# A change to a kernel

A Trainium2 kernel in raw Bass. Each change is traced through the code before it is run; then its result is given, and at the end why.

## The inputs

From the reference program:

~~~python
kernel_name = 'mk_early_fusion_d4_tok_img1024_r4_3685f7'
~~~

The reference program's inputs, by name, type and shape:

~~~text
x: float32 [16, 3, 128, 128]
txt: float32 [16, 32, 256]
L0_tok_W: float32 [256, 768]
L0_tok_b: float32 [256]
L0_attn_Wq: float32 [256, 256]
L0_attn_bq: float32 [256]
L0_attn_Wl: float32 [256, 64]
L0_attn_bl: float32 [64]
L0_attn_Wk: float32 [64, 256]
L0_attn_bk: float32 [256]
L0_attn_Wv: float32 [64, 256]
L0_attn_bv: float32 [256]
L0_attn_Wo: float32 [256, 256]
L0_attn_bo: float32 [256]
L0_ffn_router_w: float32 [256, 8]
L0_ffn_router_b: float32 [8]
L0_ffn_we_gate: float32 [8, 256, 256]
L0_ffn_we_up: float32 [8, 256, 256]
L0_ffn_we_down: float32 [8, 256, 256]
L1_attn_Wq: float32 [256, 256]
L1_attn_bq: float32 [256]
L1_attn_Wk: float32 [256, 256]
L1_attn_bk: float32 [256]
L1_attn_Wv: float32 [256, 256]
L1_attn_bv: float32 [256]
L1_attn_Wo: float32 [256, 256]
L1_attn_bo: float32 [256]
L1_attn_W1: float32 [256, 256]
L1_attn_b1: float32 [256]
L1_attn_W2: float32 [64, 256]
L1_attn_b2: float32 [64]
L1_attn_head_signatures: float32 [16, 64]
L1_ffn_w_gate: float32 [768, 256]
L1_ffn_w_up: float32 [768, 256]
L1_ffn_w_down: float32 [256, 768]
L2_attn_Wq: float32 [256, 256]
L2_attn_bq: float32 [256]
L2_attn_Wk: float32 [256, 256]
L2_attn_bk: float32 [256]
L2_attn_Wv: float32 [256, 512]
L2_attn_bv: float32 [512]
L2_attn_Wg: float32 [256, 512]
L2_attn_bg: float32 [512]
L2_attn_Wo: float32 [512, 256]
L2_attn_bo: float32 [256]
L2_ffn_Wr: float32 [8, 256]
L2_ffn_W1: float32 [8, 256, 1024]
L2_ffn_b1: float32 [8, 1024]
L2_ffn_W2: float32 [8, 1024, 256]
L2_ffn_b2: float32 [8, 256]
L3_attn_Wq: float32 [256, 256]
L3_attn_bq: float32 [256]
L3_attn_Wk: float32 [256, 256]
L3_attn_bk: float32 [256]
L3_attn_Wv: float32 [256, 256]
L3_attn_bv: float32 [256]
L3_attn_Wo: float32 [256, 256]
L3_attn_bo: float32 [256]
L3_ffn_w_router: float32 [256, 8]
L3_ffn_w1: float32 [8, 256, 1024]
L3_ffn_w2: float32 [8, 1024, 256]
L3_ffn_bias: float32 [1, 1, 256]
~~~

## The kernel

This version passes the check below. Parts that the changes do not touch are left out, as marked.

~~~python
from contextlib import ExitStack
import numpy as np
import concourse.bass as bass
from concourse import mybir
F32 = mybir.dt.float32
BF16 = mybir.dt.bfloat16
F32R = mybir.dt.float32r
U32 = mybir.dt.uint32
I32 = mybir.dt.int32
ALU = mybir.AluOpType
ACT = mybir.ActivationFunctionType
AX = mybir.AxisListType
P = 128
# ... lines 14 to 18 left out
D = 256
# ... lines 20 to 24 left out
HALF = HEADS // DK
# ... lines 26 to 28 left out
CT = TOKENS // CHUNKS
BANK = 512
WINDOW = 64
EXPERTS = 8
CAPACITY = 2 * TOKENS // EXPERTS
CR = CAPACITY // P
# ... lines 35 to 45 left out
HIDDEN = 1024
HK = HIDDEN // P
# ... lines 48 to 68 left out
BIAS, BIAS_COLS = _columns([
    ("q0", DK), ("k0", DK), ("q1", DK), ("k1", DK), ("o1", DK), ("t1", DK),
    ("q2", DK), ("k2", DK), ("q3", DK), ("k3", DK), ("b1", HK), ("b2", DK)])
# ... lines 72 to 80 left out
        self.sem = ctx.enter_context(nc.semaphore(name))
        self.before = 0
# ... lines 83 to 85 left out
    def value(self, turn, k):
        return turn * self.per + (self.before + k)
    def close(self, total):
        self.before += total
class Core:
    def __init__(self, nc, ctx):
# ... lines 92 to 130 left out
        self.hid_ready = Signal(nc, ctx, "hid_ready")
        self.out_ready = Signal(nc, ctx, "out_ready")
        self.part_made = Signal(nc, ctx, "part_made")
# ... lines 134 to 156 left out
        self.w2_split = Signal(nc, ctx, "w2_split")
# ... lines 158 to 194 left out
        self.o_copied = Signal(nc, ctx, "place_o_copied")
# ... lines 196 to 198 left out
def col(core, name, rows=P):
# ... lines 200 to 205 left out
def bias(core, name, m, rows=P):
# ... lines 207 to 220 left out
def product(nc, out, lhs, rhs, start, stop):
    nc.tensor.matmul(out, lhs[0], rhs[0], start=start, stop=False)
    nc.tensor.matmul(out, lhs[0], rhs[1], start=False, stop=False)
    return nc.tensor.matmul(out, lhs[1], rhs[0], start=False, stop=stop)
# ... lines 225 to 253 left out
def boundary(nc, core, first=None, final=None, kept=None, ahead=(), rows_to=None, made=None, by_place=False, added=False):
# ... lines 255 to 265 left out
    with nc.Block() as block:
        @block.tensor
        def _(pe):
# ... lines 269 to 281 left out
            for i in range(IMAGES if made is None and first is None and not added else 0):
# ... lines 283 to 297 left out
        def _(dve):
# ... lines 299 to 304 left out
            for i in range(0, IMAGES if made is not None else 0, 4):
                dve.wait_ge(core.made_in[i // 4].sem, 32)
                nc.vector.tensor_tensor(made[:, 0, i:i + 4, :], made[:, 0, i:i + 4, :], made[:, 1, i:i + 4, :], ALU.add)
                dve.drain()
                nc.vector.tensor_tensor(h[:, i:i + 4, :], h[:, i:i + 4, :], made[:, 0, i:i + 4, :], ALU.add)
# ... lines 310 to 317 left out
            for i in range(IMAGES if made is None and not added else 0):
                if first is not None:
                    dve.wait_ge(core.back_ready.sem, core.back_ready.value(0, i // 2 + 1))
                    half = slice(i % 2 * PATCHES, (i % 2 + 1) * PATCHES)
# ... lines 322 to 347 left out
            nc.vector.reciprocal(core.var[:, 2, :], core.var[:, 1, :])
# ... lines 349 to 376 left out
        if final is None:
            @block.sync
            def _(sp):
                if made is not None:
# ... lines 381 to 395 left out
    if made is None and not added:
# ... lines 397 to 404 left out
def retention(nc, core, ctx):
    S = core
    R = SEQ
    HV = 2 * HD
    DV = HEADS * HV
    OK = DV // P
    G = CT // R
    UNITS = DK * IMAGES
    PER = UNITS // CHUNKS
# ... lines 414 to 416 left out
    def sb(name, shape, dt=F32):
        return ctx.enter_context(nc.sbuf_tensor(f"{name}2", shape, dt))
# ... lines 419 to 431 left out
    oT = S.yT[:, 0, :].rearrange("p (k t) -> p k t", k=OK)
    centre = sb("centre", [P, DK * HEADS])
    ps = S.ps
# ... lines 435 to 438 left out
    ring = [4, 7]
# ... lines 440 to 458 left out
    used = (S.projected, S.part_ready, S.turned_ready, S.move_ready, S.stat_ready, S.wide_ready, S.vals_ready, S.zeros_ready,
            S.pads_ready, S.scored, S.weights_ready, S.sums_ready, S.shifted, S.gate_shifted, S.peak_ready, S.exp_ready,
            S.norm_ready, S.g_ready, S.silu_ready, S.gate_exp, S.o_copied)
# ... lines 462 to 465 left out
    def bank(job):
        return ps[:, ring[place_of[job] % len(ring)] if job in place_of else head_bank[job[:2]], :]
    def done(eng, signal, count):
        eng.wait_ge(signal.sem, signal.value(0, count))
    def let_go(eng, job):
        if job in place_of:
            eng.sem_inc(S.bank_free[place_of[job] % len(ring)].sem, 1)
    def tokens(c):
        return slice(c * CT, (c + 1) * CT)
    def image(u):
        i = u % PER // DK
        return slice(i * R, (i + 1) * R)
    with nc.Block() as block:
        @block.tensor
        def _(pe):
            def claim(job):
                name, m, c = job
                if job in place_of:
                    j, n = place_of[job], len(ring)
# ... lines 485 to 524 left out
            def out_rows(job):
                _, half, c = job
                claim(job)
                done(pe, S.o_copied, G * c + 2 * (half + 1))
                wo = weight(core, "o2", OK)
                for b in range(2):
                    i = 2 * half + b
                    for k in range(OK):
                        last = nc.tensor.matmul(bank(job)[0:R, b * D:(b + 1) * D], oT[:, k, i * R:(i + 1) * R], wo[:, k, :],
                                                start=k == 0, stop=k == OK - 1)
                last.then_inc(S.projected.sem, 1)
            def unit_scores(u):
# ... lines 537 to 544 left out
                for b in range(2):
                    half = slice(b * (P // 2), (b + 1) * (P // 2))
                    last = nc.tensor.matmul(scores[u % 2][0:R, b, :, :], stat[half, c % 2, m, image(u)],
                                            wide[half, c % 2, m, :, image(u)], start=True, stop=True)
# ... lines 549 to 577 left out
        def _(dve):
# ... lines 579 to 647 left out
            def normalise(i):
                done(dve, rooted, i + 1)
                nc.vector.reciprocal(mom[:, 4, :], mom[:, 3, :])
# ... lines 651 to 704 left out
        def _(act):
# ... lines 706 to 715 left out
            def take_back(job):
                _, i, c = job
                done(act, S.projected, number[job] + 1)
                nc.scalar.activation(oT[:, :, i * R:(i + 1) * R], bank(job)[:, 0:OK * R].rearrange("p (t r) -> p t r", r=R),
                                     ACT.Copy).then_inc(S.o_copied.sem, 1)
# ... lines 721 to 775 left out
            nc.gpsimd.memset(ones, 1.0)
            pool.drain()
            pool.sem_inc(S.zeros_ready.sem, 1)
            for i in range(IMAGES):
                done(pool, S.norm_ready, i + 1)
                if i % G == 0:
                    done(pool, S.silu_ready, i // G + 1)
                if i >= 2:
                    done(pool, S.projected, number["back", (i - 2) % G, (i - 2) // G] + 1)
                nc.gpsimd.tensor_tensor(scaled[:, i % 2], norm[:, i % 2].rearrange("p n d -> p (n d)"), silu[:, i // G % 2, i % G, :],
                                        ALU.mult).then_inc(gated.sem, 1)
    S.projected.close(len(head_jobs) + len(loop_jobs))
    raw_taken.close(2 * DK * CHUNKS)
    swap_taken.close(2 * DK * CHUNKS)
    for s in (q_turned, k_turned, S.silu_ready):
        s.close(CHUNKS)
    q_wide.close(DK * CHUNKS)
    for s in (S.zeros_ready, S.pads_ready):
        s.close(1)
    for s in (S.scored, S.weights_ready, S.sums_ready, sums_copied):
        s.close(UNITS)
    for s in (S.vals_ready, S.g_ready, squared, spread_ready, rooted, S.norm_ready, gated, S.o_copied):
        s.close(IMAGES)
    for b in range(len(ring)):
        S.bank_free[b].close(len(range(b, len(loop_jobs), len(ring))))
def image_attention(nc, core, ctx, layer):
    S = core
    R = SEQ
    softmax = layer == 0
    UNITS = DK * IMAGES
    PER = UNITS // CHUNKS
    LAG = 2
    WB = 3
    def sb(name, shape, dt=F32):
        return ctx.enter_context(nc.sbuf_tensor(f"{name}{layer}", shape, dt))
    stat = sb("stat", [P, 2, DK, CT])
    wide = sb("wide", [P, 2, DK, QUAD, CT])
    vals = sb("vals", [R, 2, CT // R, HEADS // 2, 4, HD])
    units_of = sb("ones_padded", [R, 4, HD])
    weights = sb("weights", [R, WB, HALF, R])
    recip = sb("recip", [P, R])
    oT = sb("oT", [P, 2, DK, CT])
    shifts = sb("move_shifts", [P, DK, QUAD])
    if softmax:
        probs = sb("probs", [R, 2, HALF, R])
        peak = sb("peak", [R, 2, HALF])
        latT = sb("latT", [LATENT, CT])
    else:
        soft = sb("soft", [P, 2, 4, DK, CT])
    ps = S.ps
    ident = col(core, "ident")
# ... lines 827 to 834 stand in the diff
        next_at = {0: [("lat", 0)], 1: [("q", 0)], 2: [("k", 0)], 3: [("k", 1)], 5: [("q", 1)], 6: [("v", 0)], 7: [("v", 1)]}
    else:
        next_at = {0: [("q", 0), ("q", 1)], 1: [("k", 0), ("k", 1)], 6: [("v", 0)], 7: [("v", 1)]}
    out_at = (0, 4) if softmax else (0, 7)
    by_step = {}
    for c in range(CHUNKS):
        for at in range(PER):
            found = [("out", half, c - 1) for half in range(2) if c >= 1 and at == out_at[half]]
            if c + 1 < CHUNKS:
                found += [(name, m, c + 1) for name, m in next_at.get(at, ())]
            by_step[c * PER + at] = found
    by_step[UNITS - 1].append(("out", 0, CHUNKS - 1))
    by_step[UNITS] = [("out", 1, CHUNKS - 1)]
    head_jobs = [(name, m, 0) for name, m in inputs]
    loop_jobs = [job for s in range(UNITS + 1) for job in by_step[s]]
    number = {job: j for j, job in enumerate(head_jobs + loop_jobs)}
    place_of = {job: j for j, job in enumerate(loop_jobs)}
    head_bank = {("lat", 0): 7, ("q", 0): 0, ("q", 1): 1, ("k", 0): 2, ("k", 1): 3, ("v", 0): 4, ("v", 1): 5}
    used = (S.projected, S.queries_ready, S.keys_ready, S.hidden_ready, S.rows_ready, S.pads_ready, S.zeros_ready,
            S.scored, S.shifted, S.exponent, S.rows_turned, S.expanded, S.valued, S.o_copied, S.soft_ready, S.part_ready)
    for s in used + tuple(S.bank_free):
        s.turns(0)
    def bank(job):
        return ps[:, ring[place_of[job] % len(ring)] if job in place_of else head_bank[job[:2]], :]
    def done(eng, signal, count):
        eng.wait_ge(signal.sem, signal.value(0, count))
    def let_go(eng, job):
        if job in place_of:
            eng.sem_inc(S.bank_free[place_of[job] % len(ring)].sem, 1)
    def tokens(c):
        return slice(c * CT, (c + 1) * CT)
    def image(u):
        i = u % PER // DK
        return slice(i * R, (i + 1) * R)
    with nc.Block() as block:
        @block.tensor
        def _(pe):
            def claim(job):
                if job in place_of:
                    j, n = place_of[job], len(ring)
                    if j >= n:
                        done(pe, S.bank_free[j % n], j // n)
                    elif j >= 1:
                        done(pe, S.rows_ready, DK)
            def project(job):
                name, m, c = job
                claim(job)
                if layer == 0 and name == "k":
                    done(pe, S.hidden_ready, c + 1)
                    at = LAT["k0"][0] + m * P
                    last = nc.tensor.matmul(bank(job)[:, 0:CT], S.lat[:, at:at + P], latT[:, :], start=True, stop=True)
# ... lines 886 to 892 left out
            def out_rows(job):
                _, half, c = job
                claim(job)
                done(pe, S.o_copied, PER * c + 4 * (half + 1))
                for b in range(2):
                    i = 2 * half + b
                    for k in range(DK):
                        last = nc.tensor.matmul(bank(job)[0:R, b * D:(b + 1) * D], oT[:, c % 2, k, i * R:(i + 1) * R],
                                                weight(core, f"o{layer}", DK)[:, k, :], start=k == 0, stop=k == DK - 1)
                last.then_inc(S.projected.sem, 1)
            def value_rows(job):
                _, half, c = job
                claim(job)
                if layer == 0:
                    done(pe, S.hidden_ready, c + 1)
                at = LAT["v0"][0]
                for b in range(2):
                    i = 2 * half + b
                    for k in range(1 if layer == 0 else DK):
                        if layer == 0:
                            lhs, rhs = latT[:, i * R:(i + 1) * R], S.lat[:, at:at + D]
                        else:
                            lhs, rhs = S.xT[:, k, c * CT + i * R:c * CT + (i + 1) * R], weight(core, "v3", DK)[:, k, :]
                        last = nc.tensor.matmul(bank(job)[0:R, b * D:(b + 1) * D], lhs, rhs, start=k == 0,
                                                stop=k == (0 if layer == 0 else DK - 1))
                last.then_inc(S.projected.sem, 1)
            def unit_scores(u):
                c, m = u // PER, u % DK
                if u % PER == 0:
                    done(pe, S.queries_ready, DK * (c + 1) if softmax else c + 1)
                    done(pe, S.keys_ready, DK * (c + 1) if softmax else c + 1)
                if u >= 2:
                    done(pe, S.shifted, u - 1)
                for b in range(2):
                    half = slice(b * (P // 2), (b + 1) * (P // 2))
                    last = nc.tensor.matmul(scores[u % 2][0:R, b, :, :], stat[half, c % 2, m, image(u)],
                                            wide[half, c % 2, m, :, image(u)], start=True, stop=True)
                last.then_inc(S.scored.sem, 1)
            def unit_turn(u):
                done(pe, S.exponent, u + 1)
                if u == 0:
                    done(pe, S.rows_ready, DK)
                else:
                    done(pe, S.expanded, u)
                for n in range(HALF):
                    last = nc.tensor.transpose(turned[0:R, n // 4, n % 4, :], probs[:, u % 2, n, :], ident[0:R, 0:R])
                last.then_inc(S.rows_turned.sem, 1)
            def unit_values(u):
                c, m, i = u // PER, u % DK, u % PER // DK
                done(pe, S.expanded if softmax else S.shifted, u + 1)
                if u == 0:
# ... lines 944 to 956 stand in the diff
                for job in by_step[step]:
                    {"v": value_rows, "out": out_rows}.get(job[0], project)(job)
            pe.wait_ge(S.weights_in.sem, 96)
            if layer > 0:
                pe.wait_ge(S.last_in.sem, 32)
            for job in head_jobs:
                (value_rows if job[0] == "v" else project)(job)
            for s in range(UNITS + LAG):
                if s < UNITS:
                    unit_scores(s)
                if softmax and 1 <= s <= UNITS:
                    unit_turn(s - 1)
                if s < UNITS:
                    fill(s)
                if s >= LAG:
                    unit_values(s - LAG)
            fill(UNITS)
        @block.vector
        def _(dve):
            def value_bias(job):
                _, half, c = job
                done(dve, S.projected, number[job] + 1)
                if c >= 2:
                    done(dve, S.valued, PER * (c - 1))
                pairs = lambda ap: ap.rearrange("p (a q d) -> p a q d", q=2, d=HD)
                for b in range(2):
                    nc.vector.tensor_tensor(vals[:, c % 2, 2 * half + b, :, 0:4:3, :], pairs(bank(job)[0:R, b * D:(b + 1) * D]),
                                            pairs(row(core, f"v{layer}", R)), ALU.add)
                dve.drain()
                dve.sem_inc(S.rows_ready.sem, 1)
                let_go(dve, job)
            def add_rows(job):
                _, half, c = job
                done(dve, S.projected, number[job] + 1)
                images = range(4 * c + 2 * half, 4 * c + 2 * half + 2)
                for b, i in enumerate(images):
                    nc.vector.tensor_tensor(S.h[:, i, :], bank(job)[0:R, b * D:(b + 1) * D], S.h[:, i, :], ALU.add)
                dve.drain()
                let_go(dve, job)
                for i in images:
                    nc.vector.bn_stats(S.stats[:, i, :], S.h[:, i, :])
                dve.drain()
                for i in images:
                    nc.vector.bn_aggr(S.moments[:, i, :], S.stats[:, i, :])
            def unit_peak(u):
                src = scores[u % 2][0:R]
                done(dve, S.scored, u + 1)
                pk = peak[:, u % 2, :].rearrange("p (b n) -> p b n", b=2)
                nc.vector.tensor_reduce(pk, src, AX.X, ALU.max)
                dve.drain()
                if u >= 2:
                    done(dve, S.rows_turned, u - 1)
                nc.vector.tensor_tensor(probs[:, u % 2].rearrange("p (b n) r -> p b n r", b=2), src,
                                        pk.unsqueeze(3).broadcast_to([R, 2, 4, R]), ALU.subtract)
                dve.drain()
                dve.sem_inc(S.shifted.sem, 1)
            def unit_mask(u):
                done(dve, S.scored, u + 1)
                if u >= WB:
                    done(dve, S.valued, u - WB + 1)
                at = SEQC["causal"][0]
                mask = S.seqc[:, at:at + SEQ].unsqueeze(1).unsqueeze(1).broadcast_to([SEQ, 2, 4, SEQ])
                nc.vector.tensor_tensor(weights[:, u % WB].rearrange("p (b n) r -> p b n r", b=2), scores[u % 2][0:R], mask, ALU.mult)
                dve.drain()
                dve.sem_inc(S.shifted.sem, 1)
            def unit_scale(u):
                c, m = u // PER, u % DK
# ... lines 1024 to 1032 stand in the diff
                if step == 0:
                    done(dve, S.hidden_ready, 2 * c + n + 1)
                    nc.vector.scalar_tensor_tensor(e, x, -1.0, x, ALU.mult, ALU.min).then_inc(S.soft_ready.sem, 1)
                elif step == 1:
                    done(dve, S.part_ready, 4 * c + n + 1)
                    nc.vector.tensor_scalar(w, e, 1.0, None, ALU.add).then_inc(S.soft_ready.sem, 1)
                else:
                    done(dve, S.part_ready, 4 * c + 2 + n + 1)
                    nc.vector.scalar_tensor_tensor(e, w, 1.0, e, ALU.subtract, ALU.subtract)
                    nc.vector.scalar_tensor_tensor(x, x, 0.0, ln, ALU.max, ALU.add)
                    dve.drain()
                    if n == 0:
                        nc.vector.tensor_tensor(x, x, e, ALU.subtract).then_inc(S.soft_ready.sem, 1)
                    else:
                        if c >= 2:
                            done(dve, S.scored, PER * (c - 1))
                        nc.vector.tensor_tensor(stat[:, c % 2], x, e, ALU.subtract).then_inc(S.queries_ready.sem, 1)
            dve.wait_ge(S.weights_in.sem, 96)
            if layer > 0:
                dve.wait_ge(S.last_in.sem, 32)
            else:
                for m in range(DK):
                    nc.vector.tensor_scalar(shifts[:, m, :], headmask, bias(core, "k0", m), None, ALU.mult)
                dve.drain()
                dve.sem_inc(S.pads_ready.sem, 1)
            nc.vector.tensor_tensor(S.h[:, :, :], S.h[:, :, :], row(core, f"o{layer}", R).unsqueeze(1).broadcast_to([R, IMAGES, D]),
                                    ALU.add)
            if not softmax:
                for step in range(3):
                    for n in (0, 1):
                        softplus(0, n, step)
            for half in range(2):
                value_bias(("v", half, 0))
            for s in range(UNITS + LAG + 1):
                if s >= LAG + 1:
                    unit_scale(s - LAG - 1)
                if s < UNITS:
                    (unit_peak if softmax else unit_mask)(s)
                    for job in by_step[s]:
                        if job[0] == "v":
                            value_bias(job)
                        elif job[0] == "out":
                            add_rows(job)
                    c, at = divmod(s, PER)
                    if not softmax and c + 1 < CHUNKS:
                        for n, step in {1: [(0, 0)], 2: [(1, 0)], 3: [(0, 1)], 4: [(1, 1)], 5: [(0, 2)], 6: [(1, 2)]}.get(at, ()):
                            softplus(c + 1, n, step)
            for job in by_step[UNITS]:
                add_rows(job)
        @block.scalar
        def _(act):
# ... lines 1084 to 1150 left out
            if softmax:
# ... lines 1152 to 1155 left out
            if not softmax:
# ... lines 1157 to 1159 left out
            for s in range(UNITS + 1):
                if softmax:
# ... lines 1162 to 1166 left out
                if s < UNITS:
                    for job in by_step[s]:
                        evict(job)
                    if not softmax and c + 1 < CHUNKS:
# ... lines 1171 to 1184 left out
    for s in (S.scored, S.shifted, S.valued, S.o_copied):
        s.close(UNITS)
    if softmax:
# ... lines 1188 to 1199 left out
    for b in range(len(ring)):
        S.bank_free[b].close(len(range(b, len(loop_jobs), len(ring))))
def place_attention(nc, core, ctx):
    S = core
    S.far = ctx.enter_context(nc.sbuf_tensor("far", [8, 5 * P], BF16))
# ... lines 1205 to 1209 left out
    PER = GROUPS // CHUNKS3
    def sb(name, shape, dt=F32):
        return ctx.enter_context(nc.sbuf_tensor(name, shape, dt))
# ... lines 1213 to 1228 left out
    ps = S.ps
# ... lines 1230 to 1232 left out
    made = ps[:, 6, 0:2 * P].rearrange("p (m t) -> p m t", m=DK)
# ... lines 1234 to 1240 left out
    oT = S.xT
# ... lines 1242 to 1252 left out
    for s in (S.flat_ready, S.flat_copied, S.projected, S.queries_ready, S.keys_ready, S.hidden_ready, S.signed_ready, S.rows_ready,
              S.pads_ready, S.zeros_ready, S.scored, S.shifted, S.exponent, S.rows_turned,
              S.expanded, S.valued, S.o_copied, S.gate_shifted, S.gate_exp, S.sig_made, *S.bank_free):
# ... lines 1256 to 1260 left out
    def tokens(n):
        return slice(n * P, (n + 1) * P)
    def natural(ap):
        return ap.rearrange("p (m b j) -> p b m j", m=DK, b=2)
    with nc.Block() as block:
        @block.tensor
        def _(pe):
# ... lines 1268 to 1271 left out
            def project(job):
# ... lines 1273 to 1275 left out
                src = oT if name == "out" else S.xT
                if name == "out":
                    pe.wait_ge(S.o_copied.sem, S.o_copied.value(0, PER * (c + 1)))
# ... lines 1279 to 1304 left out
            def group_scores(n):
# ... lines 1306 to 1313 left out
                for m in range(DK):
                    for g in range(G):
                        for b in range(2):
                            half = slice(b * (P // 2), (b + 1) * (P // 2))
# ... lines 1318 to 1322 left out
            def group_values(n):
# ... lines 1324 to 1327 left out
                if n >= 1:
                    pe.wait_ge(S.o_copied.sem, S.o_copied.value(0, n))
                for m in range(DK):
                    for odd in range(2):
                        for a in range(HALF // 2):
                            lhs = vals[:, c % 2, n % PER, m * HALF // 2 + a, 2 * odd:2 * odd + 2, :].rearrange("p c d -> p (c d)")
                            b, j = divmod(2 * a + odd, QUAD)
                            last = nc.tensor.matmul(made[W * a:W * a + W, m, :], lhs, weights[:, r, b * HALF + m * QUAD + j, :],
# ... lines 1336 to 1364 left out
        def _(dve):
# ... lines 1366 to 1397 left out
            def gate_norm(c):
# ... lines 1399 to 1401 left out
                nc.vector.reciprocal(gsum[:, 0, :], gsum[:, 1, :])
# ... lines 1403 to 1416 left out
            def normalise(n):
# ... lines 1418 to 1421 left out
                nc.vector.reciprocal(share[:, :], total[:, :])
# ... lines 1423 to 1464 left out
        def _(act):
# ... lines 1466 to 1509 left out
            def expand(n):
# ... lines 1511 to 1514 left out
                for g in range(G):
                    part = slice(g * W, (g + 1) * W)
                    last = nc.scalar.activation(weights[part, r, :, part], turned[part, r], ACT.Copy)
                last.then_inc(S.expanded.sem, 1)
            def copy_out(n):
                act.wait_ge(S.valued.sem, S.valued.value(0, n + 1))
                nc.scalar.activation(oT[:, :, tokens(n)], made, ACT.Copy).then_inc(S.o_copied.sem, 1)
# ... lines 1522 to 1560 left out
    for s in (S.scored, S.shifted, S.exponent, S.rows_turned, S.expanded, S.valued, S.o_copied):
# ... lines 1562 to 1567 left out
def router(nc, core, ctx, layer, scratch, lists=None):
    S = core
    shape = [SEQ, IMAGES, EXPERTS]
    def sb(name, shape):
        return ctx.enter_context(nc.sbuf_tensor(f"{name}{layer}", shape, F32))
# ... lines 1573 to 1576 left out
    before = sb("before", [SEQ, IMAGES, EXPERTS])
# ... lines 1578 to 1583 left out
    ps = core.ps
# ... lines 1585 to 1592 left out
    if layer == 3:
        COLS = CR * EXPERTS
# ... lines 1595 to 1657 left out
    def final_bias(half):
        part = slice(half * IMAGES // 2, (half + 1) * IMAGES // 2)
        return nc.vector.tensor_tensor(S.h[:, part, :], S.h[:, part, :],
                                       row(core, "b3", SEQ).unsqueeze(1).broadcast_to([SEQ, IMAGES // 2, D]), ALU.add)
    def choices(dve):
# ... lines 1663 to 1688 left out
        nc.vector.reciprocal(top[:, 2, :], top[:, 1, :])
# ... lines 1690 to 1807 left out
def gelu_expert(nc, core, ctx, weights, scratch):
    S = core
    JOBS = HK // 2
    W1 = DK * HIDDEN
    def sb(name, shape, dt=F32):
        return ctx.enter_context(nc.sbuf_tensor(name, shape, dt))
    prepare, (flat_logits, turned_logits), turned_shares, choices, exponents, shares_out, end = router(nc, core, ctx, 2, scratch)
    PIECE = 2 * P
    share = sb("expert_share", [P, TOKENS])
    w1_parts = sb("w1_halves2", [P, 2, DK, HIDDEN], F32R)
    w2_parts = sb("w2_halves2", [P, 2, HK, D], F32R)
    x_parts = sb("x_halves2", [P, 2, DK, CT], F32R)
    act_out = sb("gelu_out2", [P, 2, 2, CT])
    hid = sb("hidden_halves2", [P, 2, HK, CT], F32R)
    w1 = weights[:, 0:W1].rearrange("p (k n) -> p k n", k=DK)
    w2 = weights[:, W1:W1 + HK * D].rearrange("p (k n) -> p k n", k=HK)
    ps = core.ps
    for s in (S.slot_ready, S.hid_ready, S.gelu_ready, S.out_ready, S.part_made, S.w_in[0], S.w_in[1], S.x_ready, S.w1_split,
              S.w2_split):
# ... lines 1827 to 1830 left out
    def tokens(t):
        return slice(t * CT, (t + 1) * CT)
    with nc.Block() as block:
# ... lines 1834 to 1838 left out
        def _(pe):
            def hidden(t):
                pe.wait_ge(x_split.sem, x_split.value(0, t + 1))
                for j in range(JOBS):
# ... lines 1843 to 1847 left out
                    for w in range(2):
                        at = (2 * j + w) * P
                        for k in range(DK):
                            last = product(nc, ps[:, 2 * (n % 2) + w, 0:CT], (w1_parts[:, 0, k, at:at + P], w1_parts[:, 1, k, at:at + P]),
                                           (x_parts[:, 0, k, :], x_parts[:, 1, k, :]), k == 0, k == DK - 1)
                    last.then_inc(S.slot_ready.sem, 1)
            def down(t):
                if t >= 2:
                    pe.wait_ge(S.part_made.sem, S.part_made.value(0, t - 1))
                for m in range(DK):
                    for k in range(HK):
                        cols = slice(m * P, (m + 1) * P)
                        if m == 0 and k % 2 == 0:
                            pe.wait_ge(S.hid_ready.sem, S.hid_ready.value(0, t * JOBS + k // 2 + 1))
                            if t == 0:
                                pe.wait_ge(S.w2_split.sem, S.w2_split.value(0, k // 2 + 1))
                        last = product(nc, ps[:, 4 + 2 * (t % 2) + m, 0:CT], (w2_parts[:, 0, k, cols], w2_parts[:, 1, k, cols]),
                                       (hid[:, 0, k, :], hid[:, 1, k, :]), k == 0, k == HK - 1)
                last.then_inc(S.out_ready.sem, 1)
# ... lines 1867 to 1869 left out
            down(0)
            turned_shares(pe)
            for t in range(1, CHUNKS):
# ... lines 1873 to 1875 left out
                down(t)
        @block.scalar
        def _(act):
# ... lines 1879 to 1882 left out
            def high_w1(j):
                cols = slice(j * PIECE, (j + 1) * PIECE)
                nc.scalar.activation(w1_parts[:, 0, :, cols], w1[:, :, cols], ACT.Copy).then_inc(w1_high.sem, 1)
            def high_w2(j):
                nc.scalar.activation(w2_parts[:, 0, 2 * j:2 * j + 2], w2[:, 2 * j:2 * j + 2], ACT.Copy).then_inc(w2_high.sem, 1)
            def gelu(t):
                for j in range(JOBS):
                    n = t * JOBS + j
                    act.wait_ge(S.slot_ready.sem, S.slot_ready.value(0, n + 1))
                    if n >= 2:
                        act.wait_ge(S.hid_ready.sem, S.hid_ready.value(0, n - 1))
# ... lines 1894 to 1913 left out
        def _(dve):
# ... lines 1915 to 1918 left out
            def low_w1(j):
                dve.wait_ge(w1_high.sem, w1_high.value(0, j + 1))
                cols = slice(j * PIECE, (j + 1) * PIECE)
                nc.vector.tensor_tensor(w1_parts[:, 1, :, cols], w1[:, :, cols], w1_parts[:, 0, :, cols].bitcast(F32),
                                        ALU.subtract).then_inc(S.w1_split.sem, 1)
            def low_w2(j):
                dve.wait_ge(w2_high.sem, w2_high.value(0, j + 1))
                part = slice(2 * j, 2 * j + 2)
                nc.vector.tensor_tensor(w2_parts[:, 1, part], w2[:, part], w2_parts[:, 0, part].bitcast(F32),
                                        ALU.subtract).then_inc(S.w2_split.sem, 1)
            def split_hidden(t):
                for j in range(JOBS):
                    n = t * JOBS + j
                    dve.wait_ge(S.gelu_ready.sem, S.gelu_ready.value(0, n + 1))
                    if j == 0 and t >= 1:
                        dve.wait_ge(S.out_ready.sem, S.out_ready.value(0, t))
                    part = hid[:, :, 2 * j:2 * j + 2, :]
                    nc.vector.tensor_copy(part[:, 0], act_out[:, n % 2])
                    dve.drain()
                    nc.vector.tensor_tensor(part[:, 1], act_out[:, n % 2], part[:, 0].bitcast(F32), ALU.subtract
                                            ).then_inc(S.hid_ready.sem, 1)
                    if t == 0:
                        low_w2(j)
            def outputs(t):
                dve.wait_ge(S.out_ready.sem, S.out_ready.value(0, t + 1))
# ... lines 1944 to 1949 left out
                dve.sem_inc(S.part_made.sem, 1)
# ... lines 1951 to 1964 left out
    for s in (S.slot_ready, S.hid_ready, S.gelu_ready):
        s.close(CHUNKS * JOBS)
    for s in (S.out_ready, S.part_made, x_high, x_split):
        s.close(CHUNKS)
    for s in (w1_high, w2_high, S.w1_split, S.w2_split):
# ... lines 1970 to 1972 left out
def sparse_experts(nc, core, ctx, dram, rows, made, later):
    S = core
# ... lines 1975 to 1980 left out
    def sb(name, shape, dt=F32):
        return ctx.enter_context(nc.sbuf_tensor(name, shape, dt))
# ... lines 1983 to 1985 left out
    logit, work, cand, first, second, chosen, before = [small[:, n] for n in range(7)]
# ... lines 1987 to 2015 left out
    ps = core.ps
# ... lines 2017 to 2031 left out
    with nc.Block() as block:
# ... lines 2033 to 2039 left out
        def _(pe):
# ... lines 2041 to 2056 left out
            def down(t, e):
                pe.wait_ge(S.hidden_high.sem, t + 1)
                if t >= 2:
                    pe.wait_ge(S.rows_scaled.sem, t - 1)
                elif t == 1:
                    pe.wait_ge(S.list_ready.sem, 2)
                for k in range(DK):
                    a = 2 * DK * D + k * D
                    w = raw[:, bass.ds(e, 1), a:a + D].rearrange("p o n -> p (o n)")
                    last = nc.tensor.matmul(y_ps[t % 2], hp[:, t % 2, k, :], w, start=k == 0, stop=k == DK - 1)
                last.then_inc(S.rows_down.sem, 1)
# ... lines 2068 to 2100 left out
            for t in range(TILES + 2):
# ... lines 2102 to 2107 left out
                if t >= 2:
                    down(t - 2, experts.pop(t - 2))
# ... lines 2110 to 2143 left out
        def _(dve):
# ... lines 2145 to 2221 left out
            nc.vector.reciprocal(share[:, 0, :], top[:, 4, :])
# ... lines 2223 to 2290 left out
        def _(pool):
# ... lines 2292 to 2297 left out
            def scatter(t):
                pool.wait_ge(S.rows_scaled.sem, t + 1)
                pool.indirect_dma_start(out=made[:, :], out_offset=bass.IndirectOffsetOnAxis(ap=target[:, t:t + 1], axis=0),
# ... lines 2301 to 2317 left out
def capacity_experts(nc, core, ctx, dram, rows_dram, final):
    S = core
    W1, W2 = DK * HIDDEN, HK * D
    JOBS = HK // 2
    def sb(name, shape, dt=F32):
        return ctx.enter_context(nc.sbuf_tensor(name, shape, dt))
    TABLE = CR * EXPERTS
    source = ctx.enter_context(nc.sbuf_tensor("row_source", [P, TABLE], U32))
    target = ctx.enter_context(nc.sbuf_tensor("row_target", [P, TABLE], U32))
    listed = sb("row_listed", [P, 2, TABLE])
    prepare, logits_of, _, choices, exponents, listed_shares, end = router(nc, core, ctx, 3, None, (source, target, listed))
    raw = [sb("w1_raw", [P, W1]), sb("w2_raw", [P, W2])]
    halves = [sb("w1_parts", [P, 2, W1], F32R), sb("w2_parts", [P, 2, W2], F32R)]
    rows = S.yT[:, :, :].rearrange("p m t -> p (m t)")[:, 3 * TOKENS // 2:3 * TOKENS // 2 + CR * D].rearrange("p (r d) -> p r d", d=D)
    rowsT = sb("rows_turned", [P, 2, DK, CAPACITY], F32R)
    act_out = sb("gelu_out", [P, 2, 2, CAPACITY])
    hid = sb("hidden_parts", [P, 2, HK, CAPACITY], F32R)
    y = sb("rows_made", [P, 2, CR, D])
    ps = core.ps
    ident = col(core, "ident")
    for s, n in ((S.w_in[0], 16), (S.w_in[1], 16), (S.xb_in, 16 * CR), (S.xb_turned, DK), (S.xb_ready, DK),
                 (S.w1_split, 1), (S.w2_split, 1), (S.slot_ready, JOBS), (S.gelu_ready, JOBS),
                 (S.high_ready, JOBS), (S.hid_ready, JOBS), (S.out_ready, CR), (S.part_made, CR), (S.y_out, 16 * CR)):
        s.turns(n)
    split = [S.w1_split, S.w2_split]
    with nc.Block() as block:
        @block.sync
        def _(sp):
            def load_weights(e, n):
                sp.wait_ge(split[n].sem, split[n].value(e, 0))
                at = n * W1
                sp.dma_start(raw[n][:, :], dram[e, :, at:at + (W1, W2)[n]]).then_inc(S.w_in[n].sem, 16)
            load_weights(0, 0)
            load_weights(0, 1)
            sp.wait_ge(S.h_ready.sem, S.h_ready.value(0, 1))
            sp.dma_start(final.rearrange("(i s) d -> s i d", s=SEQ), S.h[:, :, :]).then_inc(S.stored.sem, 16)
            for e in range(1, EXPERTS):
                load_weights(e, 0)
                load_weights(e, 1)
            sp.wait_ge(S.stored.sem, 16)
            sp.wait_ge(S.y_out.sem, S.y_out.value(EXPERTS - 1, 16 * CR))
        @block.tensor
        def _(pe):
            w1 = halves[0][:, :, :].rearrange("p h (k n) -> p h k n", k=DK)
            w2 = halves[1][:, :, :].rearrange("p h (k n) -> p h k n", k=HK)
            def transposes(e, k):
                pe.wait_ge(S.xb_in.sem, S.xb_in.value(e, 16 * CR))
                pe.wait_ge(S.xb_ready.sem, S.xb_ready.value(e, k))
                for r in range(CR):
                    last = nc.tensor.transpose(ps[:, 7, r * P:(r + 1) * P], rows[:, r, k * P:(k + 1) * P], ident)
                last.then_inc(S.xb_turned.sem, 1)
            def hidden(e):
                pe.wait_ge(S.xb_ready.sem, S.xb_ready.value(e, DK))
                pe.wait_ge(S.w1_split.sem, S.w1_split.value(e, 1))
                for j in range(JOBS):
                    pe.wait_ge(S.high_ready.sem, S.high_ready.value(e, j - 1))
                    for w in range(2):
                        at = (2 * j + w) * P
                        for k in range(DK):
# ... lines 2377 to 2382 stand in the diff
                for k in range(HK):
                    if more and k % (HK // DK) == 0:
                        transposes(e + 1, k // (HK // DK))
                    if k % 2 == 0:
                        pe.wait_ge(S.hid_ready.sem, S.hid_ready.value(e, k // 2 + 1))
                    for r in range(CR):
                        cols = slice(r * P, (r + 1) * P)
                        last = product(nc, ps[:, 4 + r, 0:D], (hid[:, 0, k, cols], hid[:, 1, k, cols]),
                                       (w2[:, 0, k, :], w2[:, 1, k, :]), k == 0, k == HK - 1)
                        if k == HK - 1:
                            last.then_inc(S.out_ready.sem, 1)
            logits_of(pe)
            for k in range(DK):
# ... lines 2396 to 2402 stand in the diff
                act.wait_ge(S.slot_ready.sem, S.slot_ready.value(e, j + 1))
                src = ps[:, 2 * (j % 2):2 * (j % 2) + 2, 0:CAPACITY]
                act.wait_ge(S.hid_ready.sem, S.hid_ready.value(e, j - 1))
                nc.scalar.activation(act_out[:, j % 2], src, ACT.Gelu_apprx_tanh).then_inc(S.gelu_ready.sem, 1)
                if j == 0:
                    act.wait_ge(S.out_ready.sem, S.out_ready.value(e, 0))
                nc.scalar.activation(hid[:, 0, 2 * j:2 * j + 2, :], src, ACT.Gelu_apprx_tanh).then_inc(S.high_ready.sem, 1)
            exponents(act)
            load_table(nc, core, ACT.Gelu_apprx_tanh)
            for e in range(EXPERTS):
                for j in range(JOBS):
                    job(e, j)
        @block.vector
        def _(dve):
            def split_weights(e, n):
                dve.wait_ge(S.w_in[n].sem, S.w_in[n].value(e, 16))
                used = (S.slot_ready, S.out_ready)[n]
                dve.wait_ge(used.sem, used.value(e, 0))
                nc.vector.tensor_copy(halves[n][:, 0, :], raw[n][:, :])
                dve.drain()
                nc.vector.tensor_tensor(halves[n][:, 1, :], raw[n][:, :], halves[n][:, 0, :].bitcast(F32),
                                        ALU.subtract).then_inc(split[n].sem, 1)
            def turn_rows(e):
                dve.wait_ge(S.slot_ready.sem, S.slot_ready.value(e, 0))
                for k in range(DK):
                    dve.wait_ge(S.xb_turned.sem, S.xb_turned.value(e, k + 1))
                    nc.vector.tensor_copy(rowsT[:, 0, k, :], ps[:, 7, 0:CAPACITY])
                    dve.drain()
                    nc.vector.tensor_tensor(rowsT[:, 1, k, :], ps[:, 7, 0:CAPACITY], rowsT[:, 0, k, :].bitcast(F32),
                                            ALU.subtract).then_inc(S.xb_ready.sem, 1)
            def jobs(e):
                for j in range(JOBS):
                    dve.wait_ge(S.gelu_ready.sem, S.gelu_ready.value(e, j + 1))
                    dve.wait_ge(S.high_ready.sem, S.high_ready.value(e, j + 1))
                    nc.vector.tensor_tensor(hid[:, 1, 2 * j:2 * j + 2, :], act_out[:, j % 2],
                                            hid[:, 0, 2 * j:2 * j + 2, :].bitcast(F32), ALU.subtract).then_inc(S.hid_ready.sem, 1)
                    if j == 0:
                        split_weights(e, 1)
            def outputs(e):
                if e >= 2:
                    dve.wait_ge(S.y_out.sem, S.y_out.value(e - 2, 16 * CR))
                for r in range(CR):
                    dve.wait_ge(S.out_ready.sem, S.out_ready.value(e, r + 1))
                    t = e * CR + r
                    nc.vector.tensor_scalar(y[:, e % 2, r, :], ps[:, 4 + r, 0:D], listed[:, 1, t:t + 1], None,
                                            ALU.mult).then_inc(S.part_made.sem, 1)
            prepare(dve)
            choices(dve)
            split_weights(0, 0)
            listed_shares(dve)
            turn_rows(0)
# ... lines 2454 to 2460 left out
        def _(pool):
            def gather(e):
                pool.wait_ge(S.xb_turned.sem, S.xb_turned.value(e, 0))
                for r in range(CR):
                    t = e * CR + r
# ... lines 2466 to 2468 left out
            def scatter(e):
                if e >= 1:
                    pool.wait_ge(S.y_out.sem, S.y_out.value(e, 0))
                for r in range(CR):
                    t = e * CR + r
                    pool.wait_ge(S.part_made.sem, S.part_made.value(e, r + 1))
# ... lines 2475 to 2487 left out
    for s in (S.w_in[0], S.w_in[1], S.xb_in, S.xb_turned, S.xb_ready, S.w1_split, S.w2_split, S.slot_ready,
              S.gelu_ready, S.high_ready, S.hid_ready, S.out_ready, S.part_made, S.y_out):
        s.close(s.per * EXPERTS)
    S.rows_kept.close(64)
def block_weights(nc, core, dve, i, part):
    S = core
# ... lines 2494 to 2500 left out
    elif part == 1:
        nc.vector.tensor_scalar(sizes[:, 0, :], sizes[:, 0, :], 1.0 / WMAX, MIN_SCALE, ALU.mult, ALU.max)
        dve.drain()
        nc.vector.reciprocal(sizes[:, 1, :], sizes[:, 0, :])
# ... lines 2505 to 2511 left out
def quantised(nc, core, ctx):
    S = core
    def sb(name, shape):
        return ctx.enter_context(nc.sbuf_tensor(name, shape, F32))
# ... lines 2516 to 2526 left out
    ps = core.ps
# ... lines 2528 to 2573 left out
    with nc.Block() as block:
# ... lines 2575 to 2676 left out
        def _(dve):
            def scale_of(n, src, unit=None):
# ... lines 2679 to 2688 left out
                nc.vector.reciprocal(scales[:, n, 3:4], scales[:, n, 2:3])
# ... lines 2690 to 2697 left out
            def lows(n):
                dve.wait_ge(S.copied.sem, S.copied.value(0, n + 1))
                for (q, count, out), (_, _, below) in zip(turned_parts(n, 0), turned_parts(n, 1)):
                    cols = slice(q * P, (q + count) * P)
                    last = nc.vector.tensor_tensor(below, like(bank(("turn", n))[:, cols], out), out.bitcast(F32), ALU.subtract)
# ... lines 2703 to 2795 left out
def build(nc, dram, out, stop=99):
    with ExitStack() as ctx:
        core = Core(nc, ctx)
        def sb(name, shape, dt=F32):
            return ctx.enter_context(nc.sbuf_tensor(name, shape, dt))
        core.h = sb("h", [SEQ, IMAGES, D])
        core.xT = sb("xT", [P, DK, TOKENS])
        core.yT = sb("yT", [P, DK, TOKENS])
        core.xn = sb("xn", [SEQ, 4, D])
        core.con = sb("con", [P, CON_COLS])
        core.bias = sb("bias_cols", [P, BIAS_COLS])
        core.rows = sb("bias_rows", [P, ROW_COLS])
        core.seqc = sb("seq_consts", [SEQ, SEQC_COLS])
        core.far_in = sb("far_in", [8, 5 * P])
        core.att = sb("att_w", [P, FIRST])
        core.lat = sb("latent_w", [LATENT, LAT_COLS])
        core.lbias = sb("latent_bias", [LATENT, 2])
        core.spare = sb("spare", [P, 1])
        core.stats = sb("stats", [SEQ, IMAGES, 6])
        core.moments = sb("moments", [SEQ, IMAGES, 2])
        core.var = sb("var", [SEQ, 6, IMAGES])
        core.ps = ctx.enter_context(nc.psum_tensor("ps", [P, 8, BANK], F32))
        core.bank_free = [Signal(nc, ctx, f"bank{n}_free") for n in range(4)]
        core.patches_in = [Signal(nc, ctx, f"patches{k}_in") for k in range(PK)]
        core.slot_free = [Signal(nc, ctx, "slot0_free"), Signal(nc, ctx, "slot1_free")]
        core.made_in = [Signal(nc, ctx, f"made{n}_in") for n in range(4)]
        core.expert_in = [Signal(nc, ctx, f"expert{n}_in") for n in range(2)]
        core.x_in = [Signal(nc, ctx, f"x{n}_in") for n in range(4)]
        core.rows_sent = [Signal(nc, ctx, f"rows{n}_sent") for n in range(4)]
        core.w_in = [Signal(nc, ctx, "weights0_in"), Signal(nc, ctx, "weights1_in")]
        core.leads = [(core.slot_free[0], 1), (core.slot_free[1], 1), (core.xc_free, 1), (core.turned_free, 1),
                      (core.sums_free, 1), (core.oturn_free, 1),
                      (core.hid_ready, 2), (core.out_ready, 2), (core.part_made, 2),
                      (core.high_ready, 2), (core.w1_split, 1), (core.w2_split, 1), (core.xb_turned, 1),
                      (core.xb_ready, 1), (core.oturn_ready, 1), (core.scaled_ready, 1)]
        run_stages(nc, core, dram, out, stop)
def run_stages(nc, core, dram, out, stop):
# ... lines 2833 to 2839 left out
        boundary(nc, core, first=(tok, patches, shift), final=None if stop else final)
# ... lines 2841 to 2855 left out
    last = stop > len(stages)
# ... lines 2857 to 2859 left out
    for n, stage in enumerate(todo):
# ... lines 2861 to 2864 left out
        rows_to = kept = made = None
        if n + 1 < len(todo):
# ... lines 2867 to 2879 left out
            elif n == 1:
                made = early.enter_context(nc.sbuf_tensor("rows_back", [SEQ, 2, IMAGES, D], F32))
                for i in range(0, IMAGES, 4):
                    for k in range(2):
                        at = k * TOKENS + i * SEQ
                        ahead.append((made[:, k, i:i + 4, :], dram["made0"][at:at + 4 * SEQ, :].rearrange("(i s) d -> s i d", s=SEQ),
# ... lines 2886 to 2890 left out
            elif n == 4:
                core.expert = early.enter_context(nc.sbuf_tensor("expert_w", [P, DK * HIDDEN + HK * D], F32))
# ... lines 2893 to 2895 left out
        boundary(nc, core, final=final if n == len(stages) - 1 else None, ahead=ahead, kept=kept, rows_to=rows_to, made=made,
# ... lines 2897 to 2903 left out
        boundary(nc, core, kept=kept, rows_to=dram["rows0"].rearrange("(i s) d -> s i d", s=SEQ), added=True)
# ... lines 2905 to 3009 left out
~~~

## The check

Each version is built for the chip and then run in the instruction-level simulator with its race detector on. The run must end, and the outputs must be finite and agree with the reference within bounds. A version can fail by a data race, a semaphore race, a deadlock, NaN or inf, wrong values, a read of memory that it has not written, or a refusal by the build. The simulator fills memory that was never written with NaN and refuses most reads of bytes that still belong to an earlier tile.

## Change 1, to the kernel above

~~~diff
--- before.py
+++ after.py
@@ -827,8 +827,9 @@
     headmask = col(core, "heads")
     scores = [ps[:, 2 * s:2 * s + 2, 0:4 * R].rearrange("p b (n r) -> p b n r", r=R) for s in range(2)]
     turned = ps[:, 4:6, 0:4 * R].rearrange("p b (n r) -> p b n r", r=R)
-    made = ps[:, 6, 0:2 * R].rearrange("p (v r) -> p v r", v=2)
-    ring = [7] if softmax else [7, 4, 5]
+    MADE = 1 if softmax else 2
+    made = [ps[:, 6 - b, 0:2 * R].rearrange("p (v r) -> p v r", v=2) for b in range(MADE)]
+    ring = [7] if softmax else [7, 4]
     inputs = [("lat", 0)] if softmax else []
     inputs += [("q", 0), ("q", 1), ("k", 0), ("k", 1), ("v", 0), ("v", 1)]
     if softmax:
@@ -944,13 +945,13 @@
                     done(pe, S.zeros_ready, 1)
                 if u % PER == 0:
                     done(pe, S.rows_ready, DK * (c + 1))
-                if u >= 1:
-                    done(pe, S.o_copied, u)
+                if u >= MADE:
+                    done(pe, S.o_copied, u - MADE + 1)
                 for v in range(2):
                     for odd in range(2):
                         for a in range(HALF // 2):
                             lhs = (vals[:, c % 2, i, m * HALF // 2 + a], units_of)[v][:, 2 * odd:2 * odd + 2, :]
-                            last = nc.tensor.matmul(made[32 * a:32 * a + 32, v, :], lhs.rearrange("p c d -> p (c d)"),
+                            last = nc.tensor.matmul(made[u % MADE][32 * a:32 * a + 32, v, :], lhs.rearrange("p c d -> p (c d)"),
                                                     weights[:, u % WB, 2 * a + odd, :], start=odd == 0, stop=odd == 1)
                 last.then_inc(S.valued.sem, 1)
             def fill(step):
@@ -1024,9 +1025,9 @@
                 done(dve, S.valued, u + 1)
                 if u % PER == 0 and c >= 2:
                     done(dve, S.projected, number["out", 1, c - 2] + 1)
-                nc.vector.reciprocal(recip[:, :], made[:, 1, :])
-                dve.drain()
-                nc.vector.tensor_tensor(oT[:, c % 2, m, image(u)], made[:, 0, :], recip[:, :], ALU.mult).then_inc(S.o_copied.sem, 1)
+                nc.vector.reciprocal(recip[:, :], made[u % MADE][:, 1, :])
+                dve.drain()
+                nc.vector.tensor_tensor(oT[:, c % 2, m, image(u)], made[u % MADE][:, 0, :], recip[:, :], ALU.mult).then_inc(S.o_copied.sem, 1)
                 dve.drain()
             def softplus(c, n, step):
                 x, e, w, ln = (soft[:, n, a, :, :] for a in range(4))
@@ -2377,6 +2378,17 @@
                             last = product(nc, ps[:, 2 * (j % 2) + w, 0:CAPACITY], (w1[:, 0, k, at:at + P], w1[:, 1, k, at:at + P]),
                                            (rowsT[:, 0, k, :], rowsT[:, 1, k, :]), k == 0, k == DK - 1)
                     last.then_inc(S.slot_ready.sem, 1)
+            def last_down(e):
+                pe.wait_ge(S.w2_split.sem, S.w2_split.value(e, 1))
+                pe.wait_ge(S.part_made.sem, S.part_made.value(e, 0))
+                for r in range(CR):
+                    cols = slice(r * P, (r + 1) * P)
+                    for k in range(HK):
+                        if r == 0 and k % 2 == 0:
+                            pe.wait_ge(S.hid_ready.sem, S.hid_ready.value(e, k // 2 + 1))
+                        last = product(nc, ps[:, 4 + r, 0:D], (hid[:, 0, k, cols], hid[:, 1, k, cols]),
+                                       (w2[:, 0, k, :], w2[:, 1, k, :]), k == 0, k == HK - 1)
+                    last.then_inc(S.out_ready.sem, 1)
             def down(e, more):
                 pe.wait_ge(S.w2_split.sem, S.w2_split.value(e, 1))
                 pe.wait_ge(S.part_made.sem, S.part_made.value(e, 0))
@@ -2396,7 +2408,10 @@
                 transposes(0, k)
             for e in range(EXPERTS):
                 hidden(e)
-                down(e, e < EXPERTS - 1)
+                if e < EXPERTS - 1:
+                    down(e, True)
+                else:
+                    last_down(e)
         @block.scalar
         def _(act):
             def job(e, j):
~~~

### Trace

1. The hunks, in order.
 - Hunk 1 (`image_attention`): `made` becomes a list, one view on bank 6 for softmax and two views on banks 6 and 5 otherwise. The non-softmax ring goes from `[7, 4, 5]` to `[7, 4]`.
 - Hunk 2 (`unit_values`): the `o_copied` wait starts at `u >= MADE` with value `u - MADE + 1`, and the matmul writes `made[u % MADE]`.
 - Hunk 3 (`unit_scale`): the reciprocal and the multiply read `made[u % MADE]`.
 - Hunk 4 (`capacity_experts`): a new `last_down`, with r outside and k inside, on banks 4 and 5; it touches `w2_split`, `part_made`, `hid_ready`, `out_ready`.
 - Hunk 5: expert 7 calls `last_down`; experts 0 to 6 call `down(e, True)`.

2. Sizes. `D` is 256 and DK is 2. The four `made_in` signals over `range(0, IMAGES, 4)` give 16 images. Jobs use `2 * half + b`, so a chunk has 4 images, PER = 8, CHUNKS = 4 and UNITS = 32. `made` is cut with `2 * R` columns for R = 64, 128 fp32, well inside a 2 KiB bank.

3. Softmax layer. MADE = 1, so `6 - b` gives bank 6 only, `u >= 1` waits for `o_copied` u, and `u % 1` is 0. The ring is still `[7]`. This layer emits what it emitted before, and `turned` on banks 4 and 5 meets nothing new.

4. Who else holds bank 5 in the other layer? `scores` holds banks 0 to 3. `turned` is written only by `unit_turn`, which runs under `if softmax`. The ring no longer contains 5. What remains is `head_bank`, where `("v", 1)` is 5: `value_rows` writes it before the loop and `value_bias(("v", 1, 0))` reads it. Unit 1 is the first to write `made[1]`, with no `o_copied` wait. Does anything put it after that read? Unit 0 ran `done(pe, S.rows_ready, DK * (c + 1))`, that is 2, and the second increment follows `dve.drain()` after the bank 5 read. The tensor queue has passed that wait before unit 1.

5. Reuse of the two `made` banks.
 - Unit 2 writes bank 6 and waits for `o_copied` 1, raised by the multiply of `unit_scale(0)`. The reciprocal before it is drained, so both reads of bank 6 are finished.
 - Unit 3 waits for 2, and its bank 5 readers were in `unit_scale(1)`.
 - Unit 17 waits for 16, from `unit_scale(15)`, an odd unit.
 - Unit 31 waits for 30, from `unit_scale(29)`, also odd.
 The bank being written is always the one that the unit two back has released, while the Vector engine may be reading the other bank. The PSUM page of the Trainium skill counts a collision by bank and quadrant, so writing 5 beside a read of 6 is clean.

6. Accumulation in one bank. Each `a` writes partitions `32 * a` to `32 * a + 32`, its own quadrant. For v = 0, odd 0 starts and odd 1 adds. Only afterwards does v = 1 start in that quadrant, when nothing is open. All 128 partitions of both v columns are written before `valued` rises, so `unit_scale` reads no stale bytes. `unit_scale(u)` waits `valued` u + 1, and its index matches the writer's.

7. Other buffers keyed to the looser wait. `unit_values` may now run one unit ahead of `unit_scale`. It reads `weights[:, u % WB]`, which `unit_mask(u)` overwrites only after `valued` u - 2, and `vals[:, c % 2]`, which `value_bias` rewrites only after `valued` PER * (c - 1). Neither guard rested on `o_copied`. `recip` is written and read on the Vector queue with a drain between and another after the multiply.

8. The ring of two: job numbers. Step 0: q0 is 0, q1 is 1. Step 1: k0 is 2, k1 is 3. Step 6: v0 is 4. Step 7: v1 is 5. Step 8: out0 is 6, q0 is 7, q1 is 8. Step 9: 9 and 10. Step 14: 11. Step 15: out1 is 12, v1 is 13. Even jobs take bank 7, odd jobs bank 4.
 - Job 0 takes bank 7, which holds no head job here since `inputs` has no "lat".
 - Job 1 takes bank 4, the home of head v0, and waits `rows_ready` 2 through `elif j >= 1`.
 - Job 2 waits `bank_free[0]` 1 and job 3 waits `bank_free[1]` 1.
 Each bank's next release can come only after its next claim, so no other increment can fill a count, although two engines release. `close` uses `len(ring)`, so the totals follow.

9. Does a two-bank ring deadlock? The tight place is step 8, where job 8 needs job 6 released in the same step.
 - Job 6 needs bank 7 released by job 4, which `value_bias` does at Vector step 6, and `o_copied` 4 from `unit_scale(3)` at Vector step 6.
 - Job 8 waits for `add_rows` of job 6 at Vector step 8. Before it, `unit_scale(5)` needs `valued` 6, issued at tensor step 7. `unit_mask(8)` needs `scored` 9, issued ahead of `fill(8)`, and `valued` 6.
 Nothing there needs a later tensor instruction, so the Vector engine gets through.
 At step 9, jobs 9 and 10 wait for the evictions of jobs 7 and 8 at the Scalar engine's step 8. Much of `evict` is left out, so its inner waits cannot be read; the softplus chain for chunk 1 it might wait on ends at Vector step 6.

10. Later trips. At step 15, job 13 needs job 11, released at Vector step 14, where `value_bias` waits `valued` 8, reached at tensor step 9. Step 16 repeats step 8 with jobs 14 to 16. At step 31, jobs 23 and 24 are out1(2) and out0(3); job 24 waits `o_copied` 28, from `unit_scale(27)` at Vector step 30, whose `valued` 28 comes from tensor step 29. Job 25, in `fill(32)`, follows job 23's release at Vector step 31 and waits `o_copied` 32, from `unit_scale(31)` at Vector step 34, whose `valued` 32 came from tensor step 33. Every wait looks backwards.

11. `last_down(7)`: CAPACITY is 256, CR = 2, HK = 8. It opens with the same `w2_split` and `part_made` waits as `down`. For r = 0, k = 0, 2, 4, 6 wait `hid_ready` 1 to 4 of turn 7. For r = 1 all eight slices are already covered. `hid[:, 0]` is covered too, as `jobs` waits `high_ready` before the increment of `hid_ready`. The chain in bank 4 starts at k = 0, r = 0 and stops at k = 7; bank 5 follows.

12. Does the earlier `out_ready` hurt? It rises once per r, two in all, as `close(s.per * EXPERTS)` expects. `outputs(7)` reads bank `4 + r` after count r + 1, so bank 4 is read while bank 5 is written: different banks, complete chain. Scatters wait `part_made` per r. `w2` is the view defined in the tensor body, and expert 7 has no transposes to lose, because `more` was already false.

13. Weighing. No SBUF is added, and no operand changes engine or memory kind. The riskiest new access is unit 1's write of bank 5, closed by `done(pe, S.rows_ready, DK * (c + 1))` at unit 0. The remaining doubt is the unseen Scalar evictions under the shorter ring. The forecast is that the version passes.

Verdict before the run: it passes the check (chance of passing: 91 in 100).

### Result

The version passed the check. It also gave the right result on a Trainium2 chip.

## Why change 1 passed

A near version failed with a data race:

~~~text
PsumBankConflict: PSUM bank conflict (core 0): PE WRITE(ps) and the earlier DVE READ(ps) both use PSUM bank 6, partitions 0-31, and nothing orders them: the earlier instruction is DVE instruction #85 and engine PE is only synchronized with DVE instructions through #83.
Prior Instruction I-1595 : DVE TensorTensor out=[dt.float32@oT0_set:[[1536, 128], [1, 96]]] in=[dt.float32@ps_set+3072:[[4096, 128], [1, 96]], dt.float32@recip0_set:[[96, 128], [1, 96]]] op=AluOpType.mult  update:S[place_o_copied]++1
[cut]
~~~

From that version to this one:

~~~diff
--- before.py
+++ after.py
@@ -828,6 +828,7 @@
     scores = [ps[:, 2 * s:2 * s + 2, 0:4 * R].rearrange("p b (n r) -> p b n r", r=R) for s in range(2)]
     turned = ps[:, 4:6, 0:4 * R].rearrange("p b (n r) -> p b n r", r=R)
-    made = ps[:, 6, 0:4 * R].rearrange("p (b v r) -> p b v r", b=2, v=2)
-    ring = [7] if softmax else [7, 4, 5]
+    MADE = 1 if softmax else 2
+    made = [ps[:, 6 - b, 0:2 * R].rearrange("p (v r) -> p v r", v=2) for b in range(MADE)]
+    ring = [7] if softmax else [7, 4]
     inputs = [("lat", 0)] if softmax else []
     inputs += [("q", 0), ("q", 1), ("k", 0), ("k", 1), ("v", 0), ("v", 1)]
@@ -945,11 +946,11 @@
                 if u % PER == 0:
                     done(pe, S.rows_ready, DK * (c + 1))
-                if u >= 2:
-                    done(pe, S.o_copied, u - 1)
+                if u >= MADE:
+                    done(pe, S.o_copied, u - MADE + 1)
                 for v in range(2):
                     for odd in range(2):
                         for a in range(HALF // 2):
                             lhs = (vals[:, c % 2, i, m * HALF // 2 + a], units_of)[v][:, 2 * odd:2 * odd + 2, :]
-                            last = nc.tensor.matmul(made[32 * a:32 * a + 32, u % 2, v, :], lhs.rearrange("p c d -> p (c d)"),
+                            last = nc.tensor.matmul(made[u % MADE][32 * a:32 * a + 32, v, :], lhs.rearrange("p c d -> p (c d)"),
                                                     weights[:, u % WB, 2 * a + odd, :], start=odd == 0, stop=odd == 1)
                 last.then_inc(S.valued.sem, 1)
@@ -1025,7 +1026,7 @@
                 if u % PER == 0 and c >= 2:
                     done(dve, S.projected, number["out", 1, c - 2] + 1)
-                nc.vector.reciprocal(recip[:, :], made[:, u % 2, 1, :])
-                dve.drain()
-                nc.vector.tensor_tensor(oT[:, c % 2, m, image(u)], made[:, u % 2, 0, :], recip[:, :], ALU.mult).then_inc(S.o_copied.sem, 1)
+                nc.vector.reciprocal(recip[:, :], made[u % MADE][:, 1, :])
+                dve.drain()
+                nc.vector.tensor_tensor(oT[:, c % 2, m, image(u)], made[u % MADE][:, 0, :], recip[:, :], ALU.mult).then_inc(S.o_copied.sem, 1)
                 dve.drain()
             def softplus(c, n, step):
~~~

The easiest place to break was the overlap of one unit's `made` matmuls with the Vector reads of the unit before. The near version kept both units in bank 6 (`b=2` in columns) and waited `done(pe, S.o_copied, u - 1)`. Unit u - 1's reads in that bank were then unordered with unit u's writes.

The message fits. The earlier instruction, I-1595, is the multiply into `oT0` that reads `ps_set+3072`. That is 6 × 512, so bank 6, the even half. The Tensor write is not named; likely it is the next odd unit's matmul into the other half.

This version puts the softmax layer back to `MADE = 1`, so `done(pe, S.o_copied, u - MADE + 1)` waits for count u. In the other layer the wait still leaves one unit's reads open, but `6 - b` puts neighbours in banks 6 and 5. Dropping 5 from the ring keeps the loop's jobs out of it; the head job `("v", 1)` still uses it, ordered before unit 1 by `rows_ready`.

The rule comes from the message and from the Trainium skill's page on PSUM: two engines conflict by bank and 32-partition quadrant, even at disjoint columns.

The trace in hindsight. The forecast was right. Step 5 decided it, with steps 3 and 4: one unit per bank, and bank 5 free when unit 1 writes it.

False:
- Step 2, "R = 64, 128 fp32": the message's 96-wide operands give R = 96, so 192 fp32.
- Step 11, "CAPACITY is 256, CR = 2": a row of 1536 in `oT0` gives CT = 384; with the trace's 4 chunks, TOKENS = 1536, CAPACITY = 384, CR = 3.
- Step 1, "on banks 4 and 5": 4, 5 and 6.
- Step 12, "two in all": three.

With three, r = 2 uses bank 6 and the same per-r waits hold. Steps 9 and 10 leaned on the left-out `evict`; the pass settles that doubt about a deadlock.

To carry over. When a PSUM result is double-buffered by loosening a wait by one unit, check that the two buffers lie in different banks or different 32-partition quadrants, not merely different columns, and that every other user of the newly taken bank and quadrants has been moved off it or is ordered before or after it.
